# A change to a kernel

A Trainium2 kernel in Tile for eight cores. Each change is traced through the code before it is run; then its result is given, and at the end why.

## The inputs

From the reference program:

~~~python
kernel_name = 'mk_hybrid_d1_jaxref_r4_1b2991'
~~~

The reference program's inputs, by name, type and shape, before any split over the cores:

~~~text
L0_attn_a_x: bfloat16 [2, 1024, 1024]
L0_attn_a_w_attn: bfloat16 [3072, 1024]
L0_attn_a_w_proj: bfloat16 [1024, 1024]
L0_attn_a_adapter_wte: bfloat16 [10, 1024]
L0_attn_a_gating: bfloat16 [1]
L0_attn_b_Wqk_w: bfloat16 [256, 1024]
L0_attn_b_Wqk_b: bfloat16 [256]
L0_attn_b_Wv_w: bfloat16 [128, 1024]
L0_attn_b_Wv_b: bfloat16 [128]
L0_attn_b_Wo_w: bfloat16 [1024, 128]
L0_attn_b_Wo_b: bfloat16 [1024]
L0_ffn_W_base: bfloat16 [1024, 1024]
L0_ffn_b_base: bfloat16 [1024]
L0_ffn_W_router: bfloat16 [8, 1024]
L0_ffn_b_router: bfloat16 [8]
L0_ffn_lora_A: bfloat16 [8, 1024, 16]
L0_ffn_lora_B: bfloat16 [8, 16, 1024]
~~~

## The kernel

This version passes the check below. Parts that the changes do not touch are left out, as marked.

~~~python
import numpy as np
from concourse import bass, mybir
from concourse.kernels.custom_comms.operand import DstId, remote_transfer
from concourse.libnrt import (
    PhysicalAddress,
    get_dma_mask_from_physical,
    logical_to_physical_core_id,
)
F32, BF, F16 = mybir.dt.float32, mybir.dt.bfloat16, mybir.dt.float16
AF = mybir.ActivationFunctionType
ALU = mybir.AluOpType
AX = mybir.AxisListType.X
POOL = mybir.EngineType.Pool
ARMS = 256
THRESH = 115200.0
ALL = [list(range(8))]
def input_shard_spec():
    return {"L0_attn_a_x": ("core_a", None, None)}
def _phys(arm, rank):
    lg = arm.logical % 128
    return logical_to_physical_core_id(
        lg - lg % 8 + rank, arm.node_id_4 & 1, trn_type="TRN2"
    )
def _mask(src, dst, taken, want):
    free = get_dma_mask_from_physical(src, dst) & ~taken
    mine = [e for e in range(16) if free >> e & 1][:want]
    assert len(mine) == want, (src, dst, hex(free))
    return sum(1 << e for e in mine)
def _send(dst_phys, engines, sem, src, dst):
    pa = PhysicalAddress.from_phys(dst_phys)
    return remote_transfer(
        dst_ids=[DstId(rid=pa.rid, pnc=pa.pnc)],
        dma_engine_mask=engines,
        remote_sem=sem,
        src=src,
        dst=dst,
    )
def _consts():
    ident = np.eye(128, dtype=np.float32)
    rot = np.zeros((128, 128), np.float32)
# ... lines 41 to 50 left out
    c16 = np.concatenate([ident, rot, blk.astype(np.float32), onesrow, np.cos(ang), np.sin(ang)], 1)
    inv = np.tile(1.0 / np.arange(1, 9, dtype=np.float32), (128, 1))
    c32 = np.concatenate([ident, np.ones((128, 128), np.float32), inv], 1)
    return c16.astype(np.float16), c32.astype(np.float32)
def kernel(tc, ins, outs):
    nc = tc.nc
    I = {k.replace("L0_", ""): v for k, v in ins.items()}
    out = outs[0]
    c16n, c32n = _consts()
    c16d = nc.inline_tensor(c16n, name="c16")
    c32d = nc.inline_tensor(c32n, name="c32")
    mm = nc.tensor.matmul
    V, S, G, P = nc.vector, nc.scalar, nc.gpsimd, nc.tensor
    pid = nc.partition_id()
    grp = pid % 4
    x = I["attn_a_x"]
    from contextlib import ExitStack
    with ExitStack() as es:
        sb = es.enter_context(tc.sbuf_pool(name="sb", bufs=1))
        ps = es.enter_context(tc.psum_pool(name="ps", bufs=1))
        es1 = ExitStack()
        s1 = es1.enter_context(tc.sbuf_pool(name="s1", bufs=1))
        wk = es1.enter_context(tc.sbuf_pool(name="wk1", bufs=2))
        def T(shape, dt, name):
            return sb.tile(shape, dt, name=name)
        def T1(shape, dt, name):
            return s1.tile(shape, dt, name=name)
        def W(shape, dt, tag, bufs=2):
            return wk.tile(shape, dt, name=tag, tag=tag, bufs=bufs)
        def PA(shape=(128, 512), dt=F32):
            return ps.tile(list(shape), dt, name="A", tag="A", bufs=2)
        def PB(shape=(128, 512), dt=F32):
            return ps.tile(list(shape), dt, name="B", tag="B", bufs=2)
        turn = [0]
        def PX(shape=(128, 512), dt=F32):
            turn[0] ^= 1
            return (PA, PB)[turn[0]](shape, dt)
        def PS():
            return ps.tile([128, 1024], F32, name="S", tag="S", bufs=2)
        c16 = T([128, 512], F16, "c16s")
        cs16 = T1([128, 2048], F16, "cs16")
        c32 = T([128, c32n.shape[1]], F32, "c32s")
        ident, rot = c16[:, 0:128], c16[:, 128:256]
        blk, onesr16 = c16[:, 256:384], c16[:, 384:512]
        cos, sin = cs16[:, 0:1024], cs16[:, 1024:2048]
        ident32, ones32, invk = c32[:, 0:128], c32[:, 128:256], c32[:, 256:264]
        hTa = T1([128, 8, 1024], F16, "hTa")
        waT = T1([128, 8, 768], BF, "waT")
        wan = s1.tile([128, 3, 2, 1024], BF, name="wan", tag="wan")
        xn = [T1([128, 1024], BF, f"xn{t}") for t in range(8)]
        wa = I["attn_a_w_attn"].rearrange("(s r) c -> s r c", s=3)
        xt_src = x[0]
        S.dma_start(out=c16[:], in_=c16d[:, 0:512])
        for t in range(4):
            nc.sync.dma_start(out=xn[t][:], in_=xt_src[t * 128:(t + 1) * 128, :])
        for s in (1, 0, 2):
            S.dma_start(out=wan[:, s], in_=wa[s, bass.ds(grp * 256, 256), :].rearrange("(t p) c -> p t c", p=128))
        nc.sync.dma_start(out=cs16[:], in_=c16d[:, 512:2560])
        for t in range(4, 8):
            nc.sync.dma_start(out=xn[t][:], in_=xt_src[t * 128:(t + 1) * 128, :])
        S.preload_act_table_set("natural_log_exp_and_others")
        wte = T1([10, 1024], BF, "wte")
        wr = T([8, 1024], BF, "wr")
        nc.sync.dma_start(out=wte[:], in_=I["attn_a_adapter_wte"][:, :])
        nc.sync.dma_start(out=wr[:], in_=I["ffn_W_router"][:, :])
        gat = T([128, 1], BF, "gat")
        nc.sync.dma_start(out=c32[:], in_=c32d[:, :])
        nc.sync.dma_start(out=gat[:], in_=I["attn_a_gating"][:].rearrange("(o n) -> o n", o=1).to_broadcast([128, 1]))
        wpT = sb.tile([128, 8, 1024], BF, name="wpT", tag="wpf")
        sb0 = sb
        wbT = T([128, 8, 1024], BF, "wbT")
        wqkr = T([128, 8, 256], BF, "wqkr")
        wvr = T([128, 8, 128], BF, "wvr")
        nc.sync.dma_start_transpose(out=wpT[:], in_=I["attn_a_w_proj"][:, :])
        nc.sync.dma_start_transpose(out=wbT[:], in_=I["ffn_W_base"][:, :])
        nc.sync.dma_start_transpose(out=wqkr[:], in_=I["attn_b_Wqk_w"][:, :])
        nc.sync.dma_start_transpose(out=wvr[:], in_=I["attn_b_Wv_w"][:, :])
        xo = T([128, 2, 1024], BF, "xo")
        nc.sync.dma_start(
            out=xo[:], in_=x[0, bass.ds(grp * 256, 256), :].rearrange("(t p) c -> p t c", p=128)
        )
        woN = T([128, 8, 128], BF, "woN")
        nc.sync.dma_start(out=woN[:], in_=I["attn_b_Wo_w"].rearrange("(t p) c -> p t c", p=128))
        lA = T([128, 8, 8, 16], BF, "lA")
        for c in range(8):
            nc.sync.dma_start(
                out=lA[:, c], in_=I["ffn_lora_A"][:, c * 128:(c + 1) * 128, :].rearrange("e p r -> p e r")
            )
        lB = T([128, 1024], BF, "lB")
        nc.sync.dma_start(out=lB[:], in_=I["ffn_lora_B"].rearrange("e r o -> (e r) o"))
        bb = T([128, 1024], BF, "bb")
        nc.sync.dma_start(out=bb[:], in_=I["ffn_b_base"].rearrange("(o n) -> o n", o=1).to_broadcast([128, 1024]))
        wob = T([128, 1024], BF, "wob")
        nc.sync.dma_start(out=wob[:], in_=I["attn_b_Wo_b"].rearrange("(o n) -> o n", o=1).to_broadcast([128, 1024]))
        brt = T([128, 8], BF, "brt")
        nc.sync.dma_start(out=brt[:], in_=I["ffn_b_router"].rearrange("(o n) -> o n", o=1).to_broadcast([128, 8]))
        bqk = T([1, 256], BF, "bqk")
        nc.sync.dma_start(out=bqk[:], in_=I["attn_b_Wqk_b"].rearrange("(o n) -> o n", o=1))
        bv = T([1, 128], BF, "bv")
        nc.sync.dma_start(out=bv[:], in_=I["attn_b_Wv_b"].rearrange("(o n) -> o n", o=1))
        identb = T([128, 128], BF, "identb")
        V.tensor_copy(identb[:], ident)
        onesrow = T([128, 128], BF, "onesrow")
        V.tensor_copy(onesrow[:], onesr16)
        oneb = T([128, 128], BF, "oneb")
        V.memset(oneb[:], 1.0)
        blk4 = T1([128, 32], BF, "blk4")
        V.tensor_copy(blk4[:], blk[:, 0:128:4])
        one1 = T([1, 256], BF, "one1")
        V.memset(one1[:], 1.0)
        eps = T([128, 1], F32, "eps")
        V.memset(eps[:], 1e-5)
        def rsqrt_eps(dst, var):
            S.activation(dst, var, AF.Ln, bias=eps[:])
            S.activation(dst, dst, AF.Exp, scale=-0.5)
        def bn(src, dst):
            st = W([128, 2, 6], F32, "bnst", 4)
            V.bn_stats(st[:, 0, :], src[:, 0:512])
            V.bn_stats(st[:, 1, :], src[:, 512:1024])
            V.bn_aggr(dst, st[:].rearrange("p a b -> p (a b)"))
        def xtile(t, evac):
            mv = W([128, 2], F32, "mv1", 4)
            bn(xn[t][:], mv[:])
            rs = W([128, 1], F32, "rs1", 4)
            rsqrt_eps(rs[:], mv[:, 1:2])
            hh = W([128, 1024], F16, "hh", 2)
            V.tensor_scalar(hh[:], xn[t][:], mv[:, 0:1], rs[:], ALU.subtract, ALU.mult)
            p = (PA, PB)[t % 2 if t < 4 else 1]((128, 1024), F16)
            for c in range(8):
                P.transpose(p[:, c * 128:(c + 1) * 128], hh[:, c * 128:(c + 1) * 128], ident)
            evac(hTa[:, :, t * 128:(t + 1) * 128], p[:].rearrange("p (c n) -> p c n", c=8))
        def wtile(s, t, evac):
            p = (PA, PB)[t]((128, 1024), BF)
            for c in range(8):
                P.transpose(p[:, c * 128:(c + 1) * 128], wan[:, s, t, c * 128:(c + 1) * 128], identb[:])
            col = s * 256 + t * 128
            evac(waT[:, :, col:col + 128], p[:].rearrange("p (c n) -> p c n", c=8))
        qT = T1([128, 2, 1024], F16, "qT")
        kT = T1([128, 2, 1024], F16, "kT")
        vv = T1([128, 8, 256], F16, "vv")
        def qk(h, which, i):
            col = which * 256 + i * 128
            cs = slice(512 * h, 512 * h + 512)
            p, r = PB()[:], PB()[:]
            for c in range(8):
                mm(p, waT[:, c, col:col + 128], hTa[:, c, cs], start=(c == 0), stop=(c == 7))
            qb = W([128, 512], F16, "qb")
            (S.copy, V.tensor_copy)[h](qb[:], p)
            mm(r, rot, qb[:], start=True, stop=True)
            t1 = W([128, 512], F16, "t1")
            (V, G)[h].tensor_tensor(t1[:], qb[:], cos[:, cs], ALU.mult)
            t2 = W([128, 512], F16, "t2")
            V.tensor_tensor(t2[:], r, sin[:, cs], ALU.mult)
            dst = (qT, kT)[which]
            (V, G)[h].tensor_tensor(dst[:, i, cs], t1[:], t2[:], ALU.add)
        def vproj(t):
            p = PB()
            ts = slice(t * 128, t * 128 + 128)
            for c in range(8):
                mm(p[:, 0:256], hTa[:, c, ts], waT[:, c, 512:768], start=(c == 0), stop=(c == 7))
            V.tensor_copy(vv[:, t, :], p[:, 0:256])
        for t in range(2):
            xtile(t, S.copy)
        wtile(1, 0, S.copy)
        wtile(0, 0, S.copy)
        xtile(2, S.copy)
        wtile(1, 1, S.copy)
        wtile(0, 1, S.copy)
        xtile(3, S.copy)
        wtile(2, 0, V.tensor_copy)
        wtile(2, 1, V.tensor_copy)
        def qkv(h):
            for i in range(2):
                qk(h, 1, i)
                qk(h, 0, i)
                if i == 0:
                    for t in range(4 * h, 4 * h + 4):
                        vproj(t)
        qkv(0)
        wteT = T1([128, 8, 128], BF, "wteT")
        wrT = T([128, 8, 8], BF, "wrT")
        akb = T([128, 2, 128], F16, "akb")
        avb = T([128, 2, 128], F16, "avb")
        def adapter_kv():
            V.memset(wteT[:], 0.0)
            p = PB((128, 1024), BF)
            for c in range(8):
                P.transpose(p[:, c * 16:c * 16 + 10], wte[:, c * 128:(c + 1) * 128], identb[0:10, 0:10])
                P.transpose(p[:, 256 + c * 8:256 + c * 8 + 8], wr[:, c * 128:(c + 1) * 128], identb[0:8, 0:8])
            pv = p[:, 0:128].rearrange("p (c n) -> p c n", c=8)
            for j in range(4):
                V.tensor_copy(wteT[:, :, 32 * j:32 * j + 10], pv[:, :, 0:10])
            V.tensor_copy(wrT[:], p[:, 256:320].rearrange("p (c n) -> p c n", c=8))
            for i in range(2):
                p = PB()
                for c in range(8):
                    mm(p[:, 0:128], waT[:, c, 256 + i * 128:384 + i * 128], wteT[:, c, :], start=(c == 0), stop=(c == 7))
                V.tensor_tensor(akb[:, i, :], p[:, 0:128], blk, ALU.mult)
            p = PB()
            for c in range(8):
                mm(p[:, 0:256], wteT[:, c, :], waT[:, c, 512:768], start=(c == 0), stop=(c == 7))
            for i in range(2):
                V.tensor_tensor(avb[:, i, :], p[:, i * 128:(i + 1) * 128], blk, ALU.mult)
        ya = T1([128, 2, 1024], F16, "ya")
        def adapter(h):
            pa = W([128, 32, 32], F16, "pa", 1)
            V.memset(pa[:], 0.0)
            sa = PS()
            for u in range(4):
                q0 = (4 * h + u) * 128
                for i in range(2):
                    mm(sa[:, (u * 2 + i) * 128:(u * 2 + i + 1) * 128], qT[:, i, q0:q0 + 128], akb[:, i, :],
                       start=True, stop=True)
            sv = sa[:].rearrange("p (g n) -> p g n", n=32)[:, :, 0:10]
            mx = W([128, 32], F32, "amx", 1)
            V.tensor_reduce(mx[:], sv, AX, ALU.max)
            sx = W([128, 32, 10], F32, "asx", 1)
            V.tensor_tensor(sx[:], sv, mx[:].rearrange("p (g o) -> p g o", o=1).to_broadcast([128, 32, 10]), ALU.subtract)
            ex = W([128, 32, 10], F32, "aex", 1)
            S.activation(ex[:], sx[:], AF.Exp, scale=1.0 / 32.0)
            sm = W([128, 32], F32, "asm", 1)
            V.tensor_reduce(sm[:], ex[:], AX, ALU.add)
            rc = W([128, 32], F32, "arc", 1)
            V.reciprocal(rc[:], sm[:])
            rg = W([128, 32], F32, "arg", 1)
            V.tensor_scalar(rg[:], rc[:], gat[:, 0:1], None, ALU.mult)
            V.tensor_tensor(pa[:, :, 0:10], ex[:], rg[:].rearrange("p (g o) -> p g o", o=1).to_broadcast([128, 32, 10]), ALU.mult)
            pat = PB((128, 1024), F16)
            for u in range(4):
                for i in range(2):
                    g0 = (u * 2 + i) * 4
                    P.transpose(pat[:, i * 512 + u * 128:i * 512 + (u + 1) * 128],
                                pa[:, g0:g0 + 4, :].rearrange("p g n -> p (g n)"), ident)
            pas = W([128, 1024], F16, "pas", 1)
            V.tensor_copy(pas[:], pat[:])
            for i in range(2):
                p = PB()
                mm(p[:], avb[:, i, :], pas[:, i * 512:(i + 1) * 512], start=True, stop=True)
                S.copy(ya[:, i, h * 512:(h + 1) * 512], p[:])
        yT = T([128, 4, 2, 256], F16, "yT")
        yA = T([128, 8, 256], F16, "yA")
        kvA = T([128, 4, 1024], F16, "kvA")
        def slow_tiles():
            slow = s1.tile([128, 6144], BF, name="slow", tag="wan")
            mwide, mrow = slow[:, 0:1920], slow[:, 3072:5120].rearrange("p (i q) -> p i q", i=2)
            mt = slow[:, 2048:3072].rearrange("p (t n) -> p t n", t=8)
            G.memset(mwide, 0.0)
            G.affine_select(
                mwide, mwide, pattern=[[-1, 1920]], compare_op=ALU.is_ge, fill=-1e30,
                base=896, channel_multiplier=1,
            )
            G.memset(mt, 0.0)
            return mwide, mt, T1([128, 16, 4], F32, "mxa"), mrow
        def max_pass(i, mwide, mt, mxa, mrow):
            for qt in range(8):
                L = (qt + 1) * 128
                for j in range(4):
                    r = slice(32 * j, 32 * j + 32)
                    s = PS()
                    for k0 in range(0, L, 512):
                        n = min(512, L - k0)
                        mm(s[:, k0:k0 + n], qT[r, i, qt * 128:qt * 128 + 128], kT[r, i, k0:k0 + n],
                           start=True, stop=True)
                    dm = W([128, 1024], BF, "dm", 2)
                    V.tensor_tensor_reduce(
                        dm[:, 0:L], s[:, 0:L], mwide[:, 896 - 128 * qt:896 - 128 * qt + L], 1.0, -1e30,
                        ALU.add, ALU.max, mxa[:, i * 8 + qt, j:j + 1],
                    )
            V.tensor_scalar(mt.rearrange("p t (j n) -> p t j n", n=32)[:, :, :, 0], mxa[:, i * 8:i * 8 + 8, :],
                            -1.0, None, ALU.mult)
            pt = PA((128, 1024), BF)
            for qt in range(8):
                P.transpose(pt[:, qt * 128:qt * 128 + 128], mt[:, qt, :], identb[:])
            V.tensor_copy(mrow[:, i, :], pt[:])
        def attn(i, Q, mrow):
            yp, dp = PA(), PA()
            nkb = 4 * Q + 4
            for kb in range(nkb):
                q0 = max(512 * Q, 128 * kb)
                w = 512 * (Q + 1) - q0
                o = q0 - 512 * Q
                ks = slice(kb * 128, kb * 128 + 128)
                pts = []
                for jj in range(2):
                    s = PS()
                    for j2 in range(2):
                        j = 2 * jj + j2
                        r = slice(32 * j, 32 * j + 32)
                        mm(s[:, j2 * 512:j2 * 512 + w], kT[r, i, ks], qT[r, i, q0:q0 + w], start=True, stop=False)
                        mm(s[:, j2 * 512:j2 * 512 + w], onesrow[r, :], mrow[r, i, q0:q0 + w], start=False, stop=True)
                    pt = W([128, 2, 512], BF, "pt", 7)
                    S.activation(pt[:, :, 0:w], s[:].rearrange("p (j q) -> p j q", j=2)[:, :, 0:w], AF.Exp,
                                 scale=float(32 ** -0.5))
                    if q0 == 128 * kb:
                        G.affine_select(pt[:, :, 0:128], pt[:, :, 0:128], pattern=[[0, 2], [1, 128]],
                                        compare_op=ALU.is_ge, fill=0.0, base=0, channel_multiplier=-1)
                    pts.append(pt)
                for lhs_ones, acc in ((False, yp), (True, dp)):
                    for j in range(4):
                        r = slice(32 * j, 32 * j + 32)
                        l = oneb[:, 0:32] if lhs_ones else vv[:, kb, i * 128 + 32 * j:i * 128 + 32 * j + 32]
                        mm(acc[r, o:512], l, pts[j // 2][:, j % 2, 0:w], start=(kb == 0), stop=(kb == nkb - 1))
            rc = W([128, 512], F32, "rc", 2)
            V.reciprocal(rc[:], dp[:])
            yn = W([128, 512], F32, "yn", 2)
            V.tensor_tensor(yn[:], yp[:], rc[:], ALU.mult)
            cs = slice(512 * Q, 512 * Q + 512)
            G.tensor_tensor(yT[:, 2 * Q:2 * Q + 2, i, :], yn[:].rearrange("p (d q) -> p d q", d=2),
                            ya[:, i, cs].rearrange("p (d q) -> p d q", d=2), ALU.add)
        def attn_fast(i, Q):
            nkb = 4 * Q + 4
            yp, dp = PA(), PA()
            todo = []
            def av(kb, pts, o, w):
                for acc in (yp, dp):
                    for j in range(4):
                        vc = i * 128 + 32 * j
                        l = oneb[:, 0:32] if acc is dp else vv[:, kb, vc:vc + 32]
                        mm(acc[32 * j:32 * j + 32, o:512], l, pts[j // 2][:, j % 2, 0:w],
                           start=(kb == 0), stop=(kb == nkb - 1))
            for kb in range(nkb):
                q0 = max(512 * Q, 128 * kb)
                w = 512 * (Q + 1) - q0
                pts = []
                for jj in range(2):
                    s = PS()
                    for j2 in range(2):
                        r = slice(64 * jj + 32 * j2, 64 * jj + 32 * j2 + 32)
                        mm(s[:, j2 * 512:j2 * 512 + w], kT[r, i, kb * 128:kb * 128 + 128], qT[r, i, q0:q0 + w],
                           start=True, stop=True)
                    pt = W([128, 2, 512], BF, "pt", 7)
                    S.activation(pt[:, :, 0:w], s[:].rearrange("p (j q) -> p j q", j=2)[:, :, 0:w], AF.Exp,
                                 scale=float(32 ** -0.5))
                    if q0 == 128 * kb:
                        G.affine_select(pt[:, :, 0:128], pt[:, :, 0:128], pattern=[[0, 2], [1, 128]],
                                        compare_op=ALU.is_ge, fill=0.0, base=0, channel_multiplier=-1)
                    pts.append(pt)
                todo.append((kb, pts, q0 - 512 * Q, w))
                if len(todo) > 1:
                    av(*todo.pop(0))
            av(*todo.pop(0))
            ys = W([128, 512], F32, "ys", 2)
            V.tensor_copy(ys[:], yp[:])
            rc = W([128, 512], F32, "rc", 2)
            V.reciprocal(rc[:], dp[:])
            yv = yT[:, 2 * Q:2 * Q + 2, i, :]
            G.tensor_tensor(yv, ys[:].rearrange("p (d q) -> p d q", d=2), rc[:].rearrange("p (d q) -> p d q", d=2), ALU.mult)
        def attn_finish(i, Q):
            cs = slice(512 * Q, 512 * Q + 512)
            yv = yT[:, 2 * Q:2 * Q + 2, i, :]
            G.tensor_tensor(yv, yv, ya[:, i, cs].rearrange("p (d q) -> p d q", d=2), ALU.add)
        ec = ExitStack()
        cc = ec.enter_context(tc.collective(replica_groups=ALL, shared_outs=[yA[:], kvA[:]], sems=2, alternate_barrier_sems=True))
        for t in range(4, 8):
            xtile(t, V.tensor_copy)
        for i in range(2):
            attn_fast(i, 0)
        qkv(1)
        adapter_kv()
        adapter(0)
        adapter(1)
        for i in range(2):
            attn_finish(i, 0)
        nmx = W([128, 2], F32, "nmx", 1)
        for h in range(2):
            p = PB()
            cs = slice(512 * h, 512 * h + 512)
            for n, (m, i) in enumerate(((qT, 0), (qT, 1), (kT, 0), (kT, 1))):
                sq = W([128, 512], BF, "sq", 2)
                G.tensor_tensor(sq[:], m[:, i, cs], m[:, i, cs], ALU.mult)
                mm(p[32 * n:32 * n + 32, :], blk4[:], sq[:], start=True, stop=True)
            V.tensor_reduce(nmx[:, h:h + 1], p[:], AX, ALU.max)
        nm1 = W([128, 1], F32, "nm1", 1)
        V.tensor_tensor(nm1[:], nmx[:, 0:1], nmx[:, 1:2], ALU.max)
        p = PB()
        mm(p[0:1, 0:128], nm1[:], ident32, start=True, stop=True)
        nr = W([1, 128], F32, "nr", 1)
        V.tensor_copy(nr[:], p[0:1, 0:128])
        npr = W([1, 64], F32, "npr", 1)
        V.tensor_tensor(npr[:], nr[:, 0:64], nr[:, 64:128], ALU.mult)
        nx = W([1, 1], F32, "nx", 1)
        V.tensor_reduce(nx[:], npr[:], AX, ALU.max)
        okf = T1([1, 1], mybir.dt.int32, "okf")
        V.tensor_scalar(okf[:], nx[:], THRESH, None, ALU.is_le)
        for i in range(2):
            attn_fast(i, 1)
            attn_finish(i, 1)
        ok = nc.values_load(okf[:], min_val=0, max_val=1)
        with tc.If(ok == 0):
            st = slow_tiles()
            for i in range(2):
                max_pass(i, *st)
                for Q in range(2):
                    attn(i, Q, st[3])
        for arm in tc.SwitchCoreId([POOL], n=ARMS):
# ... lines 446 to 449 left out
            for d in range(4):
                dst = _phys(arm, ch + d)
                m = _mask(src, dst, taken, 4)
                taken |= m
                tr.append(_send(dst, m, cc.sems[0].sem, yT[:, d], yA[:, 2 * g:2 * g + 2, :]))
            cc.remote_dma_fused(tr)
        cc.wait_inc(cc.sems[0], 16, acquire=[yA[:]])
        es1.close()
        sb = es.enter_context(tc.sbuf_pool(name="s2", bufs=1, reuse_waits="tile"))
        wk = es.enter_context(tc.sbuf_pool(name="wk2", bufs=2, reuse_waits="tile"))
        woP = sb.tile([128, 8, 256], BF, name="woP", tag="x13")
        G.memset(woP[:], 0.0)
        G.tensor_copy(woP[:].rearrange("p t (h e) -> p t h e", e=32)[:, :, :, 0:16],
                      woN[:].rearrange("p t (h e) -> p t h e", e=16))
        woT = T([128, 2, 1024], BF, "woT")
        for i in range(2):
            p = PX((128, 1024), BF)
            for t in range(8):
                P.transpose(p[:, t * 128:(t + 1) * 128], woP[:, t, i * 128:(i + 1) * 128], identb[:])
            S.copy(woT[:, i, :], p[:])
        wq2 = T([128, 8, 8, 32], BF, "wq2")
        wk2 = T([128, 8, 8, 32], BF, "wk2")
        wv2 = T([128, 8, 8, 32], BF, "wv2")
        rawqk = wqkr[:].rearrange("p c (h e two) -> p (c h) e two", e=16, two=2)
        for n, w2 in enumerate((wq2, wk2)):
            G.memset(w2[:], 0.0)
            G.tensor_copy(w2[:].rearrange("p c h e -> p (c h) e")[:, :, 0:16], rawqk[:, :, :, n])
        G.memset(wv2[:], 0.0)
        G.tensor_copy(wv2[:].rearrange("p c h e -> p (c h) e")[:, :, 0:16],
                      wvr[:].rearrange("p c (h e) -> p (c h) e", e=16))
        bias2 = T([1, 3, 8, 32], BF, "bias2")
        G.memset(bias2[:], 0.0)
        for n in range(2):
            G.tensor_copy(bias2[0:1, n, :, 0:16], bqk[0:1, :].rearrange("p (h e two) -> p h e two", e=16, two=2)[:, :, :, n])
        G.tensor_copy(bias2[0:1, 2, :, 0:16], bv[0:1, :].rearrange("p (h e) -> p h e", e=16))
        x1 = sb.tile([128, 2, 1024], F32, name="x1", tag="x13")
        for t in range(2):
            p = PS()
            for n, c in enumerate((0, 2, 4, 6, 1, 3, 5, 7)):
                for o in range(2):
                    mm(p[:, o * 512:(o + 1) * 512], yA[:, c, t * 128:(t + 1) * 128], wpT[:, c, o * 512:(o + 1) * 512],
                       start=(n == 0), stop=(n == 7))
            for o in range(2):
                os_ = slice(o * 512, (o + 1) * 512)
                V.tensor_tensor(x1[:, t, os_], p[:, os_], xo[:, t, os_], ALU.add)
        def lnT(xt, t, hT):
            m2 = W([128, 2], F32, "m2", 2)
            bn(xt, m2[:])
            rs = W([128, 1], F32, "rs", 2)
            rsqrt_eps(rs[:], m2[:, 1:2])
            h = W([128, 1024], F16, "h", 2)
            V.tensor_scalar(h[:], xt, m2[:, 0:1], rs[:], ALU.subtract, ALU.mult)
            p = PX((128, 1024), F16)
            for c in range(8):
                P.transpose(p[:, c * 128:(c + 1) * 128], h[:, c * 128:(c + 1) * 128], ident)
            V.tensor_copy(hT[:, :, t * 128:(t + 1) * 128], p[:].rearrange("p (c n) -> p c n", c=8))
        def ffn(xin, xout, tag):
            hT = W([128, 8, 256], F16, "hT", 2)
            for t in range(2):
                xb = W([128, 1024], F32, "xb", 2)
                G.tensor_tensor(xb[:], xin[:, t, :], bb[:], ALU.add)
                lnT(xin[:, t, :], t, hT)
                ts = slice(t * 128, t * 128 + 128)
                lg = PX()
                for c in range(8):
                    mm(lg[:, 0:8], hT[:, c, ts], wrT[:, c, :], start=(c == 0), stop=(c == 7))
                z = W([128, 8], F32, "z", 2)
                V.tensor_tensor(z[:], lg[:, 0:8], brt[:], ALU.add)
                zs = W([128, 8], F32, "zs", 2)
                V.max(zs[:], z[:])
                cu = W([128, 8], F32, "cu", 2)
                V.tensor_tensor_scan(cu[:], ones32[:, 0:8], zs[:], 0.0, ALU.mult, ALU.add)
                tk = W([128, 8], F32, "tk", 2)
                V.scalar_tensor_tensor(tk[:], cu[:], -1.0, invk, ALU.add, ALU.mult)
                nt = W([128, 1], F32, "nt", 2)
                V.tensor_reduce(nt[:], tk[:], AX, ALU.max, negate=True)
# ... lines 526 to 553 left out
        for n, w2 in ((1, wk2), (0, wq2)):
# ... lines 555 to 631 left out
        x3 = sb.tile([128, 2, 1024], F32, name="x3", tag="x13")
# ... lines 633 to 643 left out
        fin = [sb0.tile([128, 8, 1024], BF, name="fin0", tag="wpf"), T([128, 8, 1024], BF, "fin1")]
# ... lines 645 to 664 left out
~~~

## The check

Each version is built for the chip and then run in the instruction-level simulator with its race detector on. The run must end, and the outputs must be finite and agree with the reference within bounds. A version can fail by a data race, a semaphore race, a deadlock, NaN or inf, wrong values, a read of memory that it has not written, or a refusal by the build. The simulator fills memory that was never written with NaN and refuses most reads of bytes that still belong to an earlier tile. Tile gives a tile its slot at its first write; tiles of one tag take their slots in the order in which the code first writes them, while other ready work may be reordered; a deadlock over slots is found when the kernel is built.

## Change 1, to the kernel above

~~~diff
--- before.py
+++ after.py
@@ -97,17 +97,26 @@
         hTa = T1([128, 8, 1024], F16, "hTa")
         waT = T1([128, 8, 768], BF, "waT")
         wan = s1.tile([128, 3, 2, 1024], BF, name="wan", tag="wan")
-        xn = [T1([128, 1024], BF, f"xn{t}") for t in range(8)]
+        xnn = [sb.tile([128, 4, 1024], BF, name=f"xn{h}", tag=f"xn{h}") for h in range(2)]
+        xn = [xnn[t // 4][:, t % 4, :] for t in range(8)]
         wa = I["attn_a_w_attn"].rearrange("(s r) c -> s r c", s=3)
         xt_src = x[0]
-        S.dma_start(out=c16[:], in_=c16d[:, 0:512])
-        for t in range(4):
-            nc.sync.dma_start(out=xn[t][:], in_=xt_src[t * 128:(t + 1) * 128, :])
-        for s in (1, 0, 2):
-            S.dma_start(out=wan[:, s], in_=wa[s, bass.ds(grp * 256, 256), :].rearrange("(t p) c -> p t c", p=128))
-        nc.sync.dma_start(out=cs16[:], in_=c16d[:, 512:2560])
+        SY = nc.sync
+        def load_x(t):
+            SY.dma_start(out=xn[t], in_=xt_src[t * 128:(t + 1) * 128, :])
+        def load_w(s):
+            SY.dma_start(out=wan[:, s], in_=wa[s, bass.ds(grp * 256, 256), :].rearrange("(t p) c -> p t c", p=128))
+        SY.dma_start(out=c16[:], in_=c16d[:, 0:512])
+        load_x(0)
+        load_x(1)
+        load_x(2)
+        load_w(1)
+        load_x(3)
+        load_w(0)
+        SY.dma_start(out=cs16[:], in_=c16d[:, 512:2560])
+        load_w(2)
         for t in range(4, 8):
-            nc.sync.dma_start(out=xn[t][:], in_=xt_src[t * 128:(t + 1) * 128, :])
+            load_x(t)
         S.preload_act_table_set("natural_log_exp_and_others")
         wte = T1([10, 1024], BF, "wte")
         wr = T([8, 1024], BF, "wr")
@@ -121,16 +130,20 @@
         wbT = T([128, 8, 1024], BF, "wbT")
         wqkr = T([128, 8, 256], BF, "wqkr")
         wvr = T([128, 8, 128], BF, "wvr")
+        nc.sync.dma_start_transpose(out=wqkr[:], in_=I["attn_b_Wqk_w"][:, :])
+        nc.sync.dma_start_transpose(out=wvr[:], in_=I["attn_b_Wv_w"][:, :])
+        woN = T([128, 8, 128], BF, "woN")
+        nc.sync.dma_start(out=woN[:], in_=I["attn_b_Wo_w"].rearrange("(t p) c -> p t c", p=128))
+        bqk = T([1, 256], BF, "bqk")
+        nc.sync.dma_start(out=bqk[:], in_=I["attn_b_Wqk_b"].rearrange("(o n) -> o n", o=1))
+        bv = T([1, 128], BF, "bv")
+        nc.sync.dma_start(out=bv[:], in_=I["attn_b_Wv_b"].rearrange("(o n) -> o n", o=1))
         nc.sync.dma_start_transpose(out=wpT[:], in_=I["attn_a_w_proj"][:, :])
         nc.sync.dma_start_transpose(out=wbT[:], in_=I["ffn_W_base"][:, :])
-        nc.sync.dma_start_transpose(out=wqkr[:], in_=I["attn_b_Wqk_w"][:, :])
-        nc.sync.dma_start_transpose(out=wvr[:], in_=I["attn_b_Wv_w"][:, :])
         xo = T([128, 2, 1024], BF, "xo")
         nc.sync.dma_start(
             out=xo[:], in_=x[0, bass.ds(grp * 256, 256), :].rearrange("(t p) c -> p t c", p=128)
         )
-        woN = T([128, 8, 128], BF, "woN")
-        nc.sync.dma_start(out=woN[:], in_=I["attn_b_Wo_w"].rearrange("(t p) c -> p t c", p=128))
         lA = T([128, 8, 8, 16], BF, "lA")
         for c in range(8):
             nc.sync.dma_start(
@@ -144,10 +157,6 @@
         nc.sync.dma_start(out=wob[:], in_=I["attn_b_Wo_b"].rearrange("(o n) -> o n", o=1).to_broadcast([128, 1024]))
         brt = T([128, 8], BF, "brt")
         nc.sync.dma_start(out=brt[:], in_=I["ffn_b_router"].rearrange("(o n) -> o n", o=1).to_broadcast([128, 8]))
-        bqk = T([1, 256], BF, "bqk")
-        nc.sync.dma_start(out=bqk[:], in_=I["attn_b_Wqk_b"].rearrange("(o n) -> o n", o=1))
-        bv = T([1, 128], BF, "bv")
-        nc.sync.dma_start(out=bv[:], in_=I["attn_b_Wv_b"].rearrange("(o n) -> o n", o=1))
         identb = T([128, 128], BF, "identb")
         V.tensor_copy(identb[:], ident)
         onesrow = T([128, 128], BF, "onesrow")
@@ -168,19 +177,22 @@
             V.bn_stats(st[:, 0, :], src[:, 0:512])
             V.bn_stats(st[:, 1, :], src[:, 512:1024])
             V.bn_aggr(dst, st[:].rearrange("p a b -> p (a b)"))
-        def xtile(t, evac):
-            mv = W([128, 2], F32, "mv1", 4)
-            bn(xn[t][:], mv[:])
-            rs = W([128, 1], F32, "rs1", 4)
-            rsqrt_eps(rs[:], mv[:, 1:2])
-            hh = W([128, 1024], F16, "hh", 2)
-            V.tensor_scalar(hh[:], xn[t][:], mv[:, 0:1], rs[:], ALU.subtract, ALU.mult)
-            p = (PA, PB)[t % 2 if t < 4 else 1]((128, 1024), F16)
+        hhs, rss, mvs = {}, {}, {}
+        def xstat(t):
+            mvs[t] = W([128, 2], F32, "mv1", 4)
+            bn(xn[t], mvs[t][:])
+            rss[t] = W([128, 1], F32, "rs1", 4)
+            rsqrt_eps(rss[t][:], mvs[t][:, 1:2])
+        def xnorm(t):
+            hhs[t] = W([128, 1024], F16, "hh", 2)
+            V.tensor_scalar(hhs[t][:], xn[t], mvs[t][:, 0:1], rss[t][:], ALU.subtract, ALU.mult)
+        def xtr(t, evac, alloc):
+            p = alloc((128, 1024), F16)
             for c in range(8):
-                P.transpose(p[:, c * 128:(c + 1) * 128], hh[:, c * 128:(c + 1) * 128], ident)
+                P.transpose(p[:, c * 128:(c + 1) * 128], hhs[t][:, c * 128:(c + 1) * 128], ident)
             evac(hTa[:, :, t * 128:(t + 1) * 128], p[:].rearrange("p (c n) -> p c n", c=8))
         def wtile(s, t, evac):
-            p = (PA, PB)[t]((128, 1024), BF)
+            p = PA((128, 1024), BF)
             for c in range(8):
                 P.transpose(p[:, c * 128:(c + 1) * 128], wan[:, s, t, c * 128:(c + 1) * 128], identb[:])
             col = s * 256 + t * 128
@@ -188,45 +200,64 @@
         qT = T1([128, 2, 1024], F16, "qT")
         kT = T1([128, 2, 1024], F16, "kT")
         vv = T1([128, 8, 256], F16, "vv")
-        def qk(h, which, i):
+        qkp, qkb = {}, {}
+        def qk_mm(h, which, i, half):
             col = which * 256 + i * 128
             cs = slice(512 * h, 512 * h + 512)
-            p, r = PB()[:], PB()[:]
-            for c in range(8):
-                mm(p, waT[:, c, col:col + 128], hTa[:, c, cs], start=(c == 0), stop=(c == 7))
-            qb = W([128, 512], F16, "qb")
-            (S.copy, V.tensor_copy)[h](qb[:], p)
-            mm(r, rot, qb[:], start=True, stop=True)
+            key = (h, which, i)
+            if half == 0:
+                qkp[key] = PB()
+            p = qkp[key]
+            for c in range(4 * half, 4 * half + 4):
+                mm(p[:], waT[:, c, col:col + 128], hTa[:, c, cs], start=(c == 0), stop=(c == 7))
+            if half == 1:
+                qkb[key] = W([128, 512], F16, "qb")
+                (S.copy, V.tensor_copy)[h](qkb[key][:], p[:])
+        def qk_rot(h, which, i):
+            cs = slice(512 * h, 512 * h + 512)
+            p, qb = qkp[h, which, i], qkb[h, which, i]
+            mm(p[:], rot, qb[:], start=True, stop=True)
             t1 = W([128, 512], F16, "t1")
-            (V, G)[h].tensor_tensor(t1[:], qb[:], cos[:, cs], ALU.mult)
+            V.tensor_tensor(t1[:], qb[:], cos[:, cs], ALU.mult)
             t2 = W([128, 512], F16, "t2")
-            V.tensor_tensor(t2[:], r, sin[:, cs], ALU.mult)
+            V.tensor_tensor(t2[:], p[:], sin[:, cs], ALU.mult)
             dst = (qT, kT)[which]
-            (V, G)[h].tensor_tensor(dst[:, i, cs], t1[:], t2[:], ALU.add)
+            V.tensor_tensor(dst[:, i, cs], t1[:], t2[:], ALU.add)
         def vproj(t):
             p = PB()
             ts = slice(t * 128, t * 128 + 128)
             for c in range(8):
                 mm(p[:, 0:256], hTa[:, c, ts], waT[:, c, 512:768], start=(c == 0), stop=(c == 7))
             V.tensor_copy(vv[:, t, :], p[:, 0:256])
-        for t in range(2):
-            xtile(t, S.copy)
-        wtile(1, 0, S.copy)
-        wtile(0, 0, S.copy)
-        xtile(2, S.copy)
+        EN = mybir.EngineType
+        man = ExitStack()
+        man.enter_context(tc.manual_schedule(engines={EN.PE, EN.Activation, EN.DVE, EN.Pool}))
+        xstat(0)
+        xnorm(0)
+        xstat(1)
+        xtr(0, S.copy, PA)
+        xnorm(1)
+        xstat(2)
+        xtr(1, S.copy, PA)
+        xnorm(2)
+        wtile(1, 0, V.tensor_copy)
         wtile(1, 1, S.copy)
+        xtr(2, S.copy, PA)
+        xstat(3)
+        xnorm(3)
+        xtr(3, S.copy, PA)
+        wtile(0, 0, V.tensor_copy)
         wtile(0, 1, S.copy)
-        xtile(3, S.copy)
+        for half in range(2):
+            qk_mm(0, 1, 0, half)
+        for half in range(2):
+            qk_mm(0, 0, 0, half)
         wtile(2, 0, V.tensor_copy)
-        wtile(2, 1, V.tensor_copy)
-        def qkv(h):
-            for i in range(2):
-                qk(h, 1, i)
-                qk(h, 0, i)
-                if i == 0:
-                    for t in range(4 * h, 4 * h + 4):
-                        vproj(t)
-        qkv(0)
+        qk_rot(0, 1, 0)
+        wtile(2, 1, S.copy)
+        qk_rot(0, 0, 0)
+        vproj(0)
+        vproj(1)
         wteT = T1([128, 8, 128], BF, "wteT")
         wrT = T([128, 8, 8], BF, "wrT")
         akb = T([128, 2, 128], F16, "akb")
@@ -357,7 +388,7 @@
             cs = slice(512 * Q, 512 * Q + 512)
             G.tensor_tensor(yT[:, 2 * Q:2 * Q + 2, i, :], yn[:].rearrange("p (d q) -> p d q", d=2),
                             ya[:, i, cs].rearrange("p (d q) -> p d q", d=2), ALU.add)
-        def attn_fast(i, Q):
+        def attn_fast(i, Q, fill, last=False):
             nkb = 4 * Q + 4
             yp, dp = PA(), PA()
             todo = []
@@ -385,56 +416,109 @@
                         G.affine_select(pt[:, :, 0:128], pt[:, :, 0:128], pattern=[[0, 2], [1, 128]],
                                         compare_op=ALU.is_ge, fill=0.0, base=0, channel_multiplier=-1)
                     pts.append(pt)
+                    fill()
                 todo.append((kb, pts, q0 - 512 * Q, w))
-                if len(todo) > 1:
+                if len(todo) > 2:
                     av(*todo.pop(0))
-            av(*todo.pop(0))
-            ys = W([128, 512], F32, "ys", 2)
+            while todo:
+                av(*todo.pop(0))
+            yv = yT[:, 2 * Q:2 * Q + 2, i, :]
+            rc = W([128, 512], F32, "rc", 1)
+            ys = W([128, 512], F32, "ys", 1)
+            if last:
+                S.activation(rc[:], dp[:], AF.Ln)
+                S.activation(rc[:], rc[:], AF.Exp, scale=-1.0)
+                V.tensor_tensor(ys[:], yp[:], rc[:], ALU.mult)
+                return lambda: V.tensor_tensor(yv, ys[:].rearrange("p (d q) -> p d q", d=2),
+                                               ya[:, i, 512 * Q:512 * Q + 512].rearrange("p (d q) -> p d q", d=2), ALU.add)
+            V.tensor_copy(rc[:], dp[:])
             V.tensor_copy(ys[:], yp[:])
-            rc = W([128, 512], F32, "rc", 2)
-            V.reciprocal(rc[:], dp[:])
-            yv = yT[:, 2 * Q:2 * Q + 2, i, :]
-            G.tensor_tensor(yv, ys[:].rearrange("p (d q) -> p d q", d=2), rc[:].rearrange("p (d q) -> p d q", d=2), ALU.mult)
-        def attn_finish(i, Q):
-            cs = slice(512 * Q, 512 * Q + 512)
-            yv = yT[:, 2 * Q:2 * Q + 2, i, :]
-            G.tensor_tensor(yv, yv, ya[:, i, cs].rearrange("p (d q) -> p d q", d=2), ALU.add)
+            V.reciprocal(rc[:], rc[:])
+            V.tensor_tensor(yv, ys[:].rearrange("p (d q) -> p d q", d=2), rc[:].rearrange("p (d q) -> p d q", d=2), ALU.mult)
+            return lambda: V.tensor_tensor(yv, yv, ya[:, i, 512 * Q:512 * Q + 512].rearrange("p (d q) -> p d q", d=2), ALU.add)
         ec = ExitStack()
         cc = ec.enter_context(tc.collective(replica_groups=ALL, shared_outs=[yA[:], kvA[:]], sems=2, alternate_barrier_sems=True))
-        for t in range(4, 8):
-            xtile(t, V.tensor_copy)
-        for i in range(2):
-            attn_fast(i, 0)
-        qkv(1)
-        adapter_kv()
-        adapter(0)
-        adapter(1)
-        for i in range(2):
-            attn_finish(i, 0)
+        woP = s1.tile([128, 8, 256], BF, name="woP", tag="wan")
+        wqk2 = sb.tile([128, 2, 8, 8, 32], BF, name="wqk2", tag="xn0")
+        wvo = sb.tile([128, 4096], BF, name="wvo", tag="xn1")
+        wq2, wk2 = wqk2[:, 0], wqk2[:, 1]
+        wv2 = wvo[:, 0:2048].rearrange("p (c h e) -> p c h e", c=8, h=8)
+        woT = wvo[:, 2048:4096].rearrange("p (i o) -> p i o", i=2)
+        bias2 = T([1, 3, 8, 32], BF, "bias2")
+        def prep_wo():
+            G.memset(woP[:], 0.0)
+            G.tensor_copy(woP[:].rearrange("p t (h e) -> p t h e", e=32)[:, :, :, 0:16],
+                          woN[:].rearrange("p t (h e) -> p t h e", e=16))
+        def prep_woT(i):
+            p = PB((128, 1024), BF)
+            for t in range(8):
+                P.transpose(p[:, t * 128:(t + 1) * 128], woP[:, t, i * 128:(i + 1) * 128], identb[:])
+            V.tensor_copy(woT[:, i, :], p[:])
+        def prep_qk(n):
+            raw = wqkr[:].rearrange("p c (h e two) -> p (c h) e two", e=16, two=2)
+            w2 = (wq2, wk2)[n]
+            G.memset(w2, 0.0)
+            G.tensor_copy(w2.rearrange("p c h e -> p (c h) e")[:, :, 0:16], raw[:, :, :, n])
+        def prep_v():
+            G.memset(wvo[:, 0:2048], 0.0)
+            G.tensor_copy(wv2.rearrange("p c h e -> p (c h) e")[:, :, 0:16],
+                          wvr[:].rearrange("p c (h e) -> p (c h) e", e=16))
+        def prep_b():
+            G.memset(bias2[:], 0.0)
+            for n in range(2):
+                G.tensor_copy(bias2[0:1, n, :, 0:16], bqk[0:1, :].rearrange("p (h e two) -> p h e two", e=16, two=2)[:, :, :, n])
+            G.tensor_copy(bias2[0:1, 2, :, 0:16], bv[0:1, :].rearrange("p (h e) -> p h e", e=16))
         nmx = W([128, 2], F32, "nmx", 1)
-        for h in range(2):
+        okf = T1([1, 1], mybir.dt.int32, "okf")
+        def norms(h):
             p = PB()
             cs = slice(512 * h, 512 * h + 512)
             for n, (m, i) in enumerate(((qT, 0), (qT, 1), (kT, 0), (kT, 1))):
                 sq = W([128, 512], BF, "sq", 2)
-                G.tensor_tensor(sq[:], m[:, i, cs], m[:, i, cs], ALU.mult)
+                V.tensor_tensor(sq[:], m[:, i, cs], m[:, i, cs], ALU.mult)
                 mm(p[32 * n:32 * n + 32, :], blk4[:], sq[:], start=True, stop=True)
             V.tensor_reduce(nmx[:, h:h + 1], p[:], AX, ALU.max)
-        nm1 = W([128, 1], F32, "nm1", 1)
-        V.tensor_tensor(nm1[:], nmx[:, 0:1], nmx[:, 1:2], ALU.max)
-        p = PB()
-        mm(p[0:1, 0:128], nm1[:], ident32, start=True, stop=True)
-        nr = W([1, 128], F32, "nr", 1)
-        V.tensor_copy(nr[:], p[0:1, 0:128])
-        npr = W([1, 64], F32, "npr", 1)
-        V.tensor_tensor(npr[:], nr[:, 0:64], nr[:, 64:128], ALU.mult)
-        nx = W([1, 1], F32, "nx", 1)
-        V.tensor_reduce(nx[:], npr[:], AX, ALU.max)
-        okf = T1([1, 1], mybir.dt.int32, "okf")
-        V.tensor_scalar(okf[:], nx[:], THRESH, None, ALU.is_le)
-        for i in range(2):
-            attn_fast(i, 1)
-            attn_finish(i, 1)
+        def bound():
+            nm1 = W([128, 1], F32, "nm1", 1)
+            V.tensor_tensor(nm1[:], nmx[:, 0:1], nmx[:, 1:2], ALU.max)
+            p = PB()
+            mm(p[0:1, 0:128], nm1[:], ident32, start=True, stop=True)
+            nr = W([1, 128], F32, "nr", 1)
+            V.tensor_copy(nr[:], p[0:1, 0:128])
+            npr = W([1, 64], F32, "npr", 1)
+            V.tensor_tensor(npr[:], nr[:, 0:64], nr[:, 64:128], ALU.mult)
+            nx = W([1, 1], F32, "nx", 1)
+            V.tensor_reduce(nx[:], npr[:], AX, ALU.max)
+            V.tensor_scalar(okf[:], nx[:], THRESH, None, ALU.is_le)
+        L = lambda f, *a: (lambda: f(*a))
+        work = []
+        def fill():
+            if work:
+                work.pop(0)()
+        def drain():
+            while work:
+                work.pop(0)()
+        evac4 = (S.copy, PB)
+        work += [L(vproj, 2), L(vproj, 3), L(xstat, 4), L(qk_mm, 0, 1, 1, 0), L(qk_mm, 0, 1, 1, 1), L(xnorm, 4), L(xstat, 5),
+                 L(qk_mm, 0, 0, 1, 0), L(qk_mm, 0, 0, 1, 1), L(qk_rot, 0, 1, 1), L(xtr, 4, *evac4), L(xnorm, 5)]
+        work[:] = [(lambda g=g: [f() for f in g]) for g in (work[0:2], work[2:5], work[5:9], work[9:11], [work[11], L(qk_rot, 0, 0, 1)])]
+        work += [(lambda: (xstat(6), xtr(5, *evac4))), (lambda: (xnorm(6), xstat(7), vproj(4))), (lambda: (xtr(6, *evac4), xnorm(7)))]
+        fins = [attn_fast(0, 0, fill)]
+        drain()
+        work += [(lambda: (xtr(7, *evac4), vproj(5))), (lambda: (qk_mm(1, 0, 0, 0), qk_mm(1, 0, 0, 1))), L(vproj, 6),
+                 (lambda: (qk_rot(1, 0, 0), vproj(7))), (lambda: (qk_mm(1, 1, 0, 0), qk_mm(1, 1, 0, 1))), L(prep_wo),
+                 (lambda: (qk_rot(1, 1, 0), qk_mm(1, 0, 1, 0), qk_mm(1, 0, 1, 1))), L(prep_qk, 1)]
+        fins.append(attn_fast(1, 0, fill))
+        drain()
+        work += [(lambda: (qk_rot(1, 0, 1), qk_mm(1, 1, 1, 0), qk_mm(1, 1, 1, 1))), L(prep_qk, 0), L(qk_rot, 1, 1, 1), L(adapter_kv),
+                 L(prep_v), L(prep_b), L(norms, 0), L(prep_woT, 0), L(norms, 1), L(prep_woT, 1), L(adapter, 0), L(bound)]
+        fins.append(attn_fast(0, 1, fill))
+        drain()
+        work += [L(adapter, 1)] + fins
+        last = attn_fast(1, 1, fill, True)
+        drain()
+        last()
+        man.close()
         ok = nc.values_load(okf[:], min_val=0, max_val=1)
         with tc.If(ok == 0):
             st = slow_tiles()
@@ -457,31 +541,6 @@
         es1.close()
         sb = es.enter_context(tc.sbuf_pool(name="s2", bufs=1, reuse_waits="tile"))
         wk = es.enter_context(tc.sbuf_pool(name="wk2", bufs=2, reuse_waits="tile"))
-        woP = sb.tile([128, 8, 256], BF, name="woP", tag="x13")
-        G.memset(woP[:], 0.0)
-        G.tensor_copy(woP[:].rearrange("p t (h e) -> p t h e", e=32)[:, :, :, 0:16],
-                      woN[:].rearrange("p t (h e) -> p t h e", e=16))
-        woT = T([128, 2, 1024], BF, "woT")
-        for i in range(2):
-            p = PX((128, 1024), BF)
-            for t in range(8):
-                P.transpose(p[:, t * 128:(t + 1) * 128], woP[:, t, i * 128:(i + 1) * 128], identb[:])
-            S.copy(woT[:, i, :], p[:])
-        wq2 = T([128, 8, 8, 32], BF, "wq2")
-        wk2 = T([128, 8, 8, 32], BF, "wk2")
-        wv2 = T([128, 8, 8, 32], BF, "wv2")
-        rawqk = wqkr[:].rearrange("p c (h e two) -> p (c h) e two", e=16, two=2)
-        for n, w2 in enumerate((wq2, wk2)):
-            G.memset(w2[:], 0.0)
-            G.tensor_copy(w2[:].rearrange("p c h e -> p (c h) e")[:, :, 0:16], rawqk[:, :, :, n])
-        G.memset(wv2[:], 0.0)
-        G.tensor_copy(wv2[:].rearrange("p c h e -> p (c h) e")[:, :, 0:16],
-                      wvr[:].rearrange("p c (h e) -> p (c h) e", e=16))
-        bias2 = T([1, 3, 8, 32], BF, "bias2")
-        G.memset(bias2[:], 0.0)
-        for n in range(2):
-            G.tensor_copy(bias2[0:1, n, :, 0:16], bqk[0:1, :].rearrange("p (h e two) -> p h e two", e=16, two=2)[:, :, :, n])
-        G.tensor_copy(bias2[0:1, 2, :, 0:16], bv[0:1, :].rearrange("p (h e) -> p h e", e=16))
         x1 = sb.tile([128, 2, 1024], F32, name="x1", tag="x13")
         for t in range(2):
             p = PS()
~~~

### Trace

1. The diff, hunk by hunk.
 - Loads: eight `xn{t}` tiles in `s1` become `xnn[0..1]` in `sb`, tags `xn0`/`xn1`. All early loads go to `nc.sync`. The small transposes, `woN`, `bqk` and `bv` move earlier.
 - `xtile` splits into `xstat`, `xnorm`, `xtr`. `wtile` always takes `PA`.
 - `qk` splits into `qk_mm` and `qk_rot`, and the rotation reuses the same PSUM tile `p`.
 - `manual_schedule` covers PE, Activation, DVE and Pool until `man.close()`.
 - `attn_fast` gains `fill` and `last`, a pipeline depth of 2, and `rc`, `ys` with one buffer.
 - `woP` goes to tag `wan`, `wqk2` to `xn0`, `wvo` to `xn1`, and `bias2` to `sb`. Norms and bound become fill work. The later preparation block goes.

2. PSUM total. `S` is 4096 bytes, two banks, times 2 = 4 banks. `A` and `B` have 2 each, which makes 8 banks. No tag is added. `PX` loses two calls, so its parity stays.

3. Loads. Every transposing DMA is still on `nc.sync`, one stream. The Trainium skill, "DMA: Bandwidth & Descriptors", warns of two transposing streams in flight; here there is one. `c16` is written before `identb` copies `ident`. `bqk`, `bv` and `woN` are written before their Pool readers in trace order, and Tile places the waits.

4. With a fixed order on four engines, does any tile's first write need a release that comes later in the same order? Prologue: `hh` has 2 slots. `xnorm(2)` needs hh0, whose reader `xtr(0)` is earlier. `xnorm(3)` needs hh1, and `xtr(1)` is earlier. `A` serves the transposes and weight tiles, each evacuated at once. `qk_mm(0,1,0)` and `qk_mm(0,0,0)` take B0 and B1, and each `qk_rot` ends with the `t2` read before `vproj(0)` and `vproj(1)` need those slots. This closes.

5. First `attn_fast(0, 0, fill)`. The twelve entries are: vproj 2, vproj 3, xstat 4, two `qk_mm` for (0,1,1), xnorm 4, xstat 5, two `qk_mm` for (0,0,1), `qk_rot(0,1,1)`, xtr 4, xnorm 5. The slices 0:2, 2:5, 5:9, 9:11 and 11 plus `qk_rot(0,0,1)` make 5 groups. Three more give 8, and 4 trips of 2 fills use 8. B holds (0,1,1) and (0,0,1) after group 3. Group 4 does `qk_rot(0,1,1)` before `xtr(4)` asks for a B slot. `xtr(5)` comes after `qk_rot(0,0,1)`. `xnorm(6)` needs hh4, read by `xtr(4)`. `xnorm(7)` needs hh5, read by `xtr(5)`. No cycle.

6. Are values ready? `av(0)` runs when `len(todo) > 2`, after kb 2, by which time `vproj(0..3)` are traced. `vproj(4)` follows `xtr(4)`. `attn_fast(1, 0, fill)` needs i=1, half 0, rotated in groups 4 and 5. Its fills start with `xtr(7)`, so `qk_mm(1, 0, 0, 0)` finds all of `hTa[..., 512:1024]`. `attn_fast(0,1)` needs `qT`/`kT` i=0 half 1, from `qk_rot(1,0,0)` and `qk_rot(1,1,0)` in that same list. `attn_fast(1,1)` needs (1,0,1) and (1,1,1), both in the third list. All precede.

7. Ring `pt` with 7 slots. After kb 2 there are 6 live, and `av(0)` leaves 4. Kb 3 makes 6 again, then `av(1)`. For Q=1, kb 7 is the same. The most is 6, so seven suffice.

8. B in the second and third lists. `qk_mm(1,0,0)` holds one and `vproj(6)` the other; then `qk_rot(1,0,0)` frees the first before `vproj(7)`. `qk_mm(1,1,0)` is held across `prep_wo`, which uses no PSUM. `qk_mm(1,0,1)` is held across `prep_qk(1)` and the drain, and `qk_rot(1,0,1)` comes before `qk_mm(1,1,1)`. Tag `qb` with 2 slots follows the same pattern.

9. A. `yp` and `dp` are first written in `av`. The preceding A users (`wtile(2,1)`, or the previous call's copies to `rc` and `ys`) are traced earlier. `adapter` takes an `S` slot in a fill, after the current `s` was read by `S.activation`. This closes.

10. Rotation in place. `mm(p[:], rot, qb[:], start=True, stop=True)` overwrites `p` while `qb` came from `p`. The write depends on `qb`, which depends on the full read, so the order is true data flow. Accumulation split in halves keeps `start=(c == 0)`, and no other group uses that bank between them.

11. `has_written` for `yp`/`dp`. Each j writes its own 32-partition quadrant, and the first kb has o = 0 and w = 512. The Trainium skill, "PSUM — Partial Sum Buffer", makes the clearing per bank and quadrant, so four groups in one bank do not disturb one another.

12. Reused SBUF tags. `woP` (4096 bytes) in `wan` (12288): its memset follows `wtile(2,1)`, the last `wan` reader, and `slow` comes after `prep_woT(1)`. `wqk2` has 2·8·8·32 = 4096 elements, as `xn0` has 4·1024. It is first written by `prep_qk(1)`, after `xnorm(3)`. `wvo` is first written by `prep_v`, after `xnorm(7)` and before `prep_woT(0)`. Each half is memset or fully copied: 0:2048 by `G.memset`, 2048:4096 by the two `woT` copies. Nothing unwritten is read.

13. Space. 16 KiB moves from `s1` to `sb`, and `bias2` adds 1536 bytes in the first phase. In the second phase `s2` drops 12288 for the three weights and 4096 for `woT`, which equals the 16384 that `xn0`/`xn1` keep. Growth is small.

14. Tail of `attn_fast`. `rc` and `ys` have one slot, and their readers are on the same DVE order. The normal path copies `dp`, takes the reciprocal and multiplies into `yT`. Last path: exp(−ln dp) = 1/dp, with dp positive, both functions in the preloaded set. DVE multiplies `yp` from PSUM by `rc` from SBUF, one PSUM tensor. The fourth list runs `adapter(1)` first, then the three `fins`, so `ya` half 1 exists before (0,1) adds it. `ya` half 0 comes from `adapter(0)` in list three. `last()` comes after the drain.

15. Norms. `norms(0)` and `norms(1)` follow all rotations; `bound` is after both, and 12 entries fit in 16 fills. `okf` is written before `values_load`.

16. Does tag `rc` asked for with 1 buffer in `attn_fast` and 2 in `attn` trouble the build? The code gives no rule either way. The slow path's uses are sequential under 1 or 2 slots: reciprocal, multiply, next call. A cycle does not arise, but the builder's view stays open. The same holds for `man` being closed while `ec` is open.

17. Left-out consumers of `wq2`, `wk2`, `wv2` and `woT` now get access patterns instead of tiles. Shapes are unchanged (`woT` is [128, 2, 1024]), and slicing works on both. The lines themselves are not printed.

18. Weighing. No fault follows from the printed lines. The riskiest new access is the `wvo` write over `xn1`, closed by `xnorm(7)` standing in the first list and `prep_v` in the third. The residual risk is the build's treatment of the mixed `rc` buffer counts. The forecast is that it passes.

Verdict before the run: it passes the check (chance of passing: 79 in 100).

### Result

The version was refused by the build.

~~~text
AssertionError: In a pool, same tags must have the same bufs, align_bytes and offset, but bufs 2 != 1 or align_bytes 32 != 32 or offset None != None for rc
~~~

## Trying a fix

Step 16 names the fault but leaves it open. In the message, 2 is the count in `attn` and 1 the count in `attn_fast`, for tag `rc` in one pool. The repair gives `attn` 1, keeping the change's smaller ring; no other printed tag is mixed.

~~~diff
--- before.py
+++ after.py
@@ -382,5 +382,5 @@
                         l = oneb[:, 0:32] if lhs_ones else vv[:, kb, i * 128 + 32 * j:i * 128 + 32 * j + 32]
                         mm(acc[r, o:512], l, pts[j // 2][:, j % 2, 0:w], start=(kb == 0), stop=(kb == nkb - 1))
-            rc = W([128, 512], F32, "rc", 2)
+            rc = W([128, 512], F32, "rc", 1)
             V.reciprocal(rc[:], dp[:])
             yn = W([128, 512], F32, "yn", 2)
~~~

Every printed request for `rc` in this pool now says 1. In `attn` the multiply into `yn` is the last read of `rc` before the next call writes it, so one slot closes no cycle. The single slots of `rc` and `ys` free 4096 bytes per partition against 1536 for `bias2` in the first phase. The early refusal may have hidden a later fault, in the left-out consumers of `wq2` or in the fixed schedule; that risk is moderate. Chance of passing: 77 in 100.

The patched version passed the check.

The run confirms that the refusal over `rc` is gone and nothing it hid fails the check; the patched version was not run on a chip. The patch cures the fault for the check: it makes the counts agree without touching the rule. It gives up the second `rc` slot in `attn`. The patched line stands under `with tc.If(ok == 0):`, and whether the inputs take that branch is not printed, so the run may show of that line only that it builds. No other printed place needs mending.

## Why change 1 failed

The builder's own message states the rule: within a pool, one tag has one `bufs`, one `align_bytes` and one `offset`. Here only the `bufs` differ. The code under `with tc.If(ok == 0):` is traced at build time whatever `ok` would hold, so the slow path's request counts too. Before the change `attn` and `attn_fast` asked for the same number, which protected the line in `attn`.

On a chip. The build refuses this version, so no program exists and nothing reaches a chip.

The trace in hindsight. Step 16 found the exact place and then dropped it: it answered with slots and cycles and left "the builder's view" open. Step 18 called this a residual risk, ranked the `wvo` write above it and forecast a pass. Its "No fault follows from the printed lines" is false: both counts of `rc` stand on printed lines.

Step 16's "The code gives no rule either way" passed over evidence. Within one pool the printed requests of a tag agree: `pt` has 7 in both attention functions, and `rc` had one count in both before the change. Tiles of one tag share its `bufs` slots, which also gives a tag a single count. The change made `rc` the one exception.

Step 14 took `rc` and `ys` as having one slot without carrying `attn` along. Its remark that their readers are on the same DVE order is also false for the last call, where `S.activation(rc[:], rc[:], AF.Exp, scale=-1.0)` reads `rc` on the Activation engine. That slip has no part in the refusal, and the patched version passes with those lines unchanged.

To carry over. When a change alters the `bufs`, `align_bytes` or `offset` of a tagged tile in one function, find every other request of that tag in the same pool, including those in a `tc.If` branch that the inputs may never take, and check that these values are equal.
